# A change to a kernel

A Trainium2 kernel in raw Bass. Each change is traced through the code before it is run; then its result is given, and at the end why.

## The inputs

From the reference program:

~~~python
kernel_name = 'mk_vit_tower_cls_d1_tok_img768_r4_3d304e'
~~~

The reference program's inputs, by name, type and shape:

~~~text
x: float32 [128, 224, 224, 3]
cls_tok: float32 [1, 1, 192]
L0_tok_W: float32 [3840, 192]
L0_tok_b: float32 [192]
L0_attn_Wq: float32 [192, 192]
L0_attn_Wk: float32 [192, 192]
L0_attn_Wv: float32 [192, 192]
L0_attn_Wo: float32 [192, 192]
L0_attn_anchor_w: float32 [6, 32, 6]
L0_attn_anchors: float32 [6, 6]
L0_attn_lam: float32 [6]
L0_ffn_weight_t: int8 [192, 192]
L0_ffn_bias: float32 [192]
~~~

## The kernel

This version passes the check below. Parts that the changes do not touch are left out, as marked.

~~~python
from contextlib import ExitStack
import concourse.bass as bass
from concourse import mybir
F32 = mybir.dt.float32
F32R = mybir.dt.float32r
BF16 = mybir.dt.bfloat16
I8 = mybir.dt.int8
ALU = mybir.AluOpType
ACT = mybir.ActivationFunctionType
AX_X = mybir.AxisListType.X
B, IMG, CH = 128, 224, 3
PT = 16
G = IMG // PT
HR = PT // 2
D = 192
H, HD = 6, 32
HG = H // 2
NTOK = G * G + 1
TP = NTOK + 1
TC = TP // 2
DC = D // 2
DA = 128
DB = D - DA
# ... lines 24 to 29 left out
ACT_INV = 50.0
EFF = 0.02 * 0.01
MAGIC = 12582912.0
GROUPS = 5
INTERIOR, LEFT, RIGHT = range(3)
Q, K, V, O = range(4)
class At:
    def __init__(self, k, r, mod):
        self.k, self.r, self.mod = k, r, mod
    def plus(self, j):
        return At(self.k, self.r + j, self.mod)
# ... lines 41 to 49 left out
    def within(self, count):
        return not self.fixed or 0 <= self.n < count
    def reuses(self, slots):
        return not self.fixed or self.n >= slots
    def count(self, per, more):
        return self.k * (self.mod * per) + (self.r * per + more)
    def landed(self, per):
        return (self.k + (self.r // self.mod + 1)) * per
    def before(self, per):
        return (self.k + self.r // self.mod) * per
def vit_block(nc, x, cls_tok, tok_w, tok_b, wq, wk, wv, wo, anchor_w, anchors, lam, ffn_w, ffn_b, out):
# ... lines 61 to 63 left out
    with ExitStack() as ctx:
        def sb(name, shape, dt=F32, where=ctx):
            return where.enter_context(nc.sbuf_tensor(name, shape, dt))
        def sem(name):
            return ctx.enter_context(nc.semaphore(name))
        banks = [ctx.enter_context(nc.psum_tensor(f"bank{i}", [128, 512], F32)) for i in range(6)]
        o_bank = ctx.enter_context(nc.psum_tensor("o_bank", [128, 2, 512], F32))
# ... lines 71 to 75 left out
        wo_hi = sb("wo_hi", [DC, 2, D], F32R)
        wo_lo = sb("wo_lo", [DC, 2, D], F32R)
        ffn_w_bf = sb("ffn_w_bf", [DC, 2, D], BF16)
# ... lines 79 to 98 left out
def build_tokens(nc, s):
    (ctx, tokens, sb, sem, banks, ident, wa_hi, wa_lo, wb, wb_rest, wo_hi, wo_lo, ffn_w_bf, ffn_bias, minus_half,
     h_dram, xn_dram, x_rows) = (
        s[n] for n in ("ctx", "tokens", "sb", "sem", "banks", "ident", "wa_hi", "wa_lo", "wb", "wb_rest", "wo_hi",
# ... lines 103 to 128 left out
    with ExitStack() as setup:
# ... lines 130 to 144 left out
        SETS = ((0, 0), (0, 1), (1, 0))
        EDGE = (1, 1)
        bias = slice(DB, DB + 1)
# ... lines 148 to 159 left out
        with nc.Block() as block:
            @block.sync
            def _(sp):
                def load(dst, src, landed=small_landed):
                    sp.dma_start(dst, src).then_inc(landed, 16)
# ... lines 165 to 177 left out
                sp.dma_start(x_t[:, 0, :], x_rows[0]).then_inc(x_landed[0], 16)
                load(tok_bias[:], s["tok_b"].rearrange("(o n) -> o n", o=1).broadcast_to([B, D]), biases_landed)
                load(ffn_bias[:], s["ffn_b"].rearrange("(o n) -> o n", o=1).broadcast_to([TC, D]), biases_landed)
                sp.wait_ge(biases_landed, 32)
            @block.gpsimd
            def _(pool):
# ... lines 184 to 192 left out
                nc.gpsimd.tensor_tensor(edge_sum[:, 0, :], w[0], w[2], ALU.add).then_inc(edge_made, 1)
                nc.gpsimd.tensor_tensor(edge_sum[:, 1, :], w[0], w[4], ALU.add).then_inc(edge_made, 1)
                nc.gpsimd.tensor_scalar(edge_sum[:, 2, :], w[4], m_left[:, 0:1], None, ALU.mult).then_inc(edge_made, 1)
                nc.gpsimd.tensor_scalar(edge_sum[:, 3, :], w[2], m_right[:, 0:1], None, ALU.mult).then_inc(edge_made, 1)
                pool.wait_ge(edge_made, 4)
                for col, (a, b) in ((INTERIOR, (edge_sum[:, 0, :], w[4])),
                                    (LEFT, (edge_sum[:, 0, :], edge_sum[:, 2, :])),
                                    (RIGHT, (edge_sum[:, 1, :], edge_sum[:, 3, :]))):
                    nc.gpsimd.tensor_tensor(edge[:, col, :], a, b, ALU.add).then_inc(edge_full, 1)
# ... lines 202 to 207 left out
                for col in range(3):
                    hi, lo = parts(rh, part, col)
# ... lines 210 to 213 left out
            def _(pe):
                pe.wait_ge(ident_made, 2)
                pe.wait_ge(small_landed, 16 * (7 + 4))
                for i in range(4):
                    for ic in range(2):
                        for oc in range(2):
                            rows = slice(ic * DA, (ic + 1) * DA) if i != O else slice(ic * DC, (ic + 1) * DC)
# ... lines 221 to 224 left out
            def _(act):
                def high(src, dst, done, **scale):
                    nc.scalar.activation(dst, src, ACT.Copy, **scale).then_inc(done, 1)
                def high_parts(n):
                    for col in range(3):
                        act.wait_ge(full_made, 3 * n + col + 1)
                        hi, lo = parts(*SETS[n], col)
# ... lines 232 to 242 left out
                for col in range(3):
                    act.wait_ge(edge_full, col + 1)
                    hi, lo = parts(*EDGE, col)
# ... lines 246 to 248 left out
            def _(dve):
                dve.wait_ge(ident_made, 2)
                diag = ident[:, :].rearrange("p (a b) -> p a b", b=PT)
                for mask, cols in ((m_right, slice(0, HR)), (m_left, slice(HR, PT))):
                    nc.vector.tensor_reduce(out=mask[:], in_=diag[:, :, cols], axis=mybir.AxisListType.XY,
                                            op=ALU.add).then_inc(masks_made, 1)
                dve.wait_ge(masks_made, 2)
                def complete(n, summed):
                    def add(j, a, b):
                        nc.vector.tensor_tensor(total[j], a, b, ALU.add).then_inc(crops_summed, 1)
# ... lines 259 to 276 left out
                    nc.vector.tensor_tensor(out[INTERIOR], total[2], right_kept, ALU.add).then_inc(full_made, 1)
                    nc.vector.scalar_tensor_tensor(out=out[LEFT], in0=right_kept, scalar=m_left[:, 0:1],
                                                   in1=total[2], op0=ALU.mult, op1=ALU.add).then_inc(full_made, 1)
                    nc.vector.scalar_tensor_tensor(out=out[RIGHT], in0=left_kept, scalar=m_right[:, 0:1],
                                                   in1=total[3], op0=ALU.mult, op1=ALU.add).then_inc(full_made, 1)
                    return summed
                def low_parts(n):
                    for col in range(3):
                        dve.wait_ge(high_copied, 3 * n + col + 1)
                        hi, lo = parts(*SETS[n], col)
# ... lines 287 to 302 left out
                for i in (Q, K, V):
                    src, hi = weight(i, 0, wa_hi, 0, DA)
                    low(weight(i, 0, wa_lo, 0, DA)[1], src, hi, i)
                    src, hi = weight(i, 1, wb, DB, 2 * DB)
# ... lines 307 to 312 left out
                nc.vector.tensor_reduce(out=kb_row[bias], in_=aw_row[bias], axis=AX_X, op=ALU.add).then_inc(bias_step, 1)
                dve.wait_ge(bias_step, 2)
                nc.vector.tensor_tensor(kb_row[bias], kb_row[bias], lam_row[bias].unsqueeze(2).broadcast_to([1, H, HD]),
                                        ALU.mult).then_inc(bias_step, 1)
# ... lines 317 to 320 left out
                nc.vector.tensor_copy(grouped(wb_rest[bias, K, :]), key_bias).then_inc(bias_step, 1)
                dve.wait_ge(bias_step, 4)
                nc.vector.tensor_tensor(grouped(wb_rest[BIAS_LO:BIAS_LO + 1, K, :]), key_bias,
                                        grouped(wb_rest[bias, K, :]).bitcast(F32), ALU.subtract).then_inc(bias_step, 1)
# ... lines 325 to 343 left out
    def rows(eng, step):
        for t in range(2):
            step(At(0, t, 2))
        with eng.Fori(1, G // 2 - 1) as k:
            for r in range(2):
                step(At(k, r, 2))
        for t in range(G - 2, G):
            step(At(0, t, 2))
# ... lines 352 to 354 left out
    with nc.Block() as block:
        @block.sync
        def _(sp):
            def step(t):
                if t.fixed and t.n == 0:
                    return
                if t.fixed and t.n == 1:
                    sp.wait_ge(cls_landed, 16)
                if t.reuses(2):
                    sp.wait_ge(reordered, t.count(G, -G))
                sp.dma_start(x_t[:, t.slot, :], x_rows[t.n]).then_inc(x_landed[t.slot], 16)
            rows(sp, step)
        @block.tensor
        def _(pe):
            def embed(t, j):
# ... lines 370 to 375 left out
                acc = token_bank(p)
# ... lines 377 to 406 left out
        def _(act):
# ... lines 408 to 417 left out
            def step(t):
                act.wait_ge(x_landed[t.slot], t.landed(16))
# ... lines 420 to 436 left out
        def _(dve):
            nc.vector.memset(h_t[:, 1, G, :], 0.0).then_inc(zeros_made, 1)
            def token_low(t, j):
                dve.wait_ge(embedded, t.count(G, j + 1))
                nc.vector.tensor_tensor(low_sum[:, j % 2, :], token_bank(j % 2)[:, D:2 * D], tok_bias[:],
                                        ALU.add).then_inc(low_made, 1)
            def token(t, j):
                if j == 0 and not (t.fixed and t.n < 2):
                    dve.wait_ge(h_stored[t.slot], t.before(16))
                    dve.wait_ge(ln_step, t.count(LN_PER, -LN_PER))
                dve.wait_ge(low_made, t.count(G, j + 1))
                nc.vector.tensor_tensor(h_t[:, t.slot, j, :], token_bank(j % 2)[:, 0:D], low_sum[:, j % 2, :],
                                        ALU.add).then_inc(h_made, 1)
            def measure(t, j):
                dve.wait_ge(h_made, t.count(G, j + 1))
                nc.vector.bn_stats(stats[:, t.slot, j, :], h_t[:, t.slot, j, :]).then_inc(stats_made, 1)
            def step(t):
                for j in range(G):
# ... lines 455 to 461 left out
                    for rh in range(2):
                        hi = xt_hi[:, p, 3 * rh:3 * rh + 3, :].bitcast(F32)
# ... lines 464 to 484 left out
        def _(pool):
            pool.dma_start(h_t[:, 0, G, :], s["cls_tok"][0, 0:1, :].broadcast_to([B, D])).then_inc(cls_landed, 16)
            pool.wait_ge(zeros_made, 1)
            pool.dma_start(h_dram[:, NTOK, :], h_t[:, 1, G, :]).then_inc(pads_stored, 16)
            pool.dma_start(xn_dram[:, NTOK, :], h_t[:, 1, G, :]).then_inc(pads_stored, 16)
            def step(t):
                if t.fixed and t.n == G - 1:
                    return
                first = t.fixed and t.n == 0
                T = G + 1 if first else G
                p = t.slot
                pool.wait_ge(stats_made, t.count(G, G))
                st = stats[:, p, 0:T, :]
                v = [ln[:, p, i, 0:T] for i in range(8)]
                at = [0]
                def link(ins):
                    at[0] += 1
                    ins.then_inc(ln_step, 1)
                    pool.wait_ge(ln_step, t.count(LN_PER, at[0]))
# ... lines 504 to 508 left out
                for j in range(T):
                    last = nc.gpsimd.tensor_scalar(xn_t[:, j, :], h_t[:, p, j, :], ln[:, p, 7, j:j + 1],
                                                   ln[:, p, 6, j:j + 1], ALU.add, ALU.mult)
# ... lines 512 to 514 left out
                if first:
# ... lines 516 to 520 left out
            rows(pool, step)
# ... lines 522 to 526 left out
def build_attention(nc, s):
    (ctx, attention, sb, sem, banks, ident, wa_hi, wa_lo, wb, wb_rest, wo_hi, wo_lo, ffn_w_bf, ffn_bias, minus_half,
     h_dram, xn_dram, out) = (
        s[n] for n in ("ctx", "attention", "sb", "sem", "banks", "ident", "wa_hi", "wa_lo", "wb", "wb_rest", "wo_hi",
                       "wo_lo", "ffn_w_bf", "ffn_bias", "minus_half", "h_dram", "xn_dram", "out"))
    h_t, xn_t, stats, ln, o_bank = (s[n] for n in ("h_t", "xn_t", "stats", "ln", "o_bank"))
    NS = 3
    ST = 3 * HD
    HP = H // 2
    TW = 64
    OR = TW + HD + 1
# ... lines 538 to 540 left out
    x_hi = tile("x_hi", [DA, NS, 2, TP], F32R)
    x_lo = tile("x_lo", [DA, NS, 2, TP], F32R)
    q_hi = tile("q_hi", [DC, NS, 2, TP], F32R)
    q_lo = tile("q_lo", [DC, NS, 2, TP], F32R)
    k_hi = tile("k_hi", [DC, NS, 2, TP], F32R)
    k_lo = tile("k_lo", [DC, NS, 2, TP], F32R)
    q_st = tile("q_st", [ST + 2, NS, H, TP], F32R)
    k_st = tile("k_st", [ST + 2, NS, H, TP], F32R)
    vals = tile("vals", [TC, NS, 2, H, TW])
    neg_max = tile("neg_max", [TC, NS, 2, H])
    max_parts = tile("max_parts", [TC, NS, 2, 2 * H], F32R)
    max_rows = tile("max_rows", [2 * H, NS, TP], F32R)
    probs = tile("probs", [TC, NS, H, 2, TP])
    o_t = tile("o_t", [OR, NS, HP, TP])
    inv_sum = tile("inv_sum", [TC, NS, 2, H])
    att = tile("att", [TC, NS, 2, D])
    a_hi = tile("a_hi", [DC, NS, 2, TP], F32R)
    a_lo = tile("a_lo", [DC, NS, 2, TP], F32R)
    h_in = tile("h_in", [TC, NS, 2, D])
    h1 = tile("h1", [TC, NS, 2, D])
    hb = tile("hb", [TC, NS, 2, D])
    st2 = tile("st2", [TC, NS, 2, 6])
    ln2 = tile("ln2", [TC, NS, 9, 2])
    qx = tile("qx", [TC, NS, 2, D])
    qx_t = tile("qx_t", [DC, NS, 2, TP], BF16)
    y = tile("y", [TC, NS, 2, D])
    S_BANK, T_BANK, MISC = banks[0:2], banks[2], banks[3:6]
    def wide(bank, parts):
        return bank[0:parts, 0:2 * TP].rearrange("p (a n) -> p a n", a=2)
    def rows(bank):
        return bank[0:TC, 0:2 * D].rearrange("p (a n) -> p a n", a=2)
    xn_landed = [sem(f"xn_landed{i}") for i in range(NS)]
    h_landed = [sem(f"h_landed{i}") for i in range(NS)]
    stacked = [sem(f"stacked{i}") for i in range(NS)]
    max_landed = [sem(f"max_landed{i}") for i in range(NS)]
    y_stored = [sem(f"y_stored{i}") for i in range(NS)]
# ... lines 577 to 580 left out
    xt_done, qp_done, kp_done, vp_done, scored, mt_done = map(sem, (
        "xt_done", "qp_done", "kp_done", "vp_done", "scored", "mt_done"))
    st_done, av_done, back_done, at_done, op_done, qt_done, ff_done = map(sem, (
        "st_done", "av_done", "back_done", "at_done", "op_done", "qt_done", "ff_done"))
    xhi_done, qhi_done, khi_done, v_done, exp_done, mrow_done, ot_done, ahi_done, qxt_done = map(sem, (
        "xhi_done", "qhi_done", "khi_done", "v_done", "exp_done", "mrow_done", "ot_done", "ahi_done", "qxt_done"))
    xlo_done, qlo_done, klo_done, max_done, mpart_done, alo_done = map(sem, (
        "xlo_done", "qlo_done", "klo_done", "max_done", "mpart_done", "alo_done"))
    sum_done, norm_done, h1_done, st2_done, quant_done, y_done = map(sem, (
        "sum_done", "norm_done", "h1_done", "st2_done", "quant_done", "y_done"))
    ln2_step, hb_done, passed = sem("ln2_step"), sem("hb_done"), sem("passed2")
# ... lines 592 to 605 stand in the diff
        def _(sp):
            def stack(n, dst, row, src):
                sp.dma_start(dst[row * HD:(row + 1) * HD, n.slot, :, :].bitcast(F32), src[:, n.slot, :, :].bitcast(F32))\
                    .then_inc(stacked[n.slot], 16)
            def load_xn(n):
                if n.reuses(NS):
                    sp.wait_ge(xt_done, n.count(1, 1 - NS))
                by_chunk = xn_dram[n.n].rearrange("(c p) d -> p c d", p=TC)
# ... lines 614 to 620 stand in the diff
                    load_xn(ahead)
                if b.within(B):
                    if b.reuses(NS):
                        sp.wait_ge(h1_done, b.count(1, 1 - NS))
                    sp.dma_start(h_in[:, b.slot, :, :], h_dram[b.n].rearrange("(c p) d -> p c d", p=TC))\
                        .then_inc(h_landed[b.slot], 16)
                if d.within(B):
                    sp.wait_ge(qhi_done, d.count(1, 1))
                    stack(d, q_st, 0, q_hi)
                    stack(d, q_st, 1, q_hi)
                    sp.wait_ge(qlo_done, d.count(1, 1))
                    stack(d, q_st, 2, q_lo)
                    sp.wait_ge(khi_done, d.count(1, 1))
                    stack(d, k_st, 0, k_hi)
                    stack(d, k_st, 2, k_hi)
                    sp.wait_ge(klo_done, d.count(1, 1))
                    stack(d, k_st, 1, k_lo)
# ... lines 638 to 647 stand in the diff
            sp.wait_ge(last_row_stored, 32)
            images(sp, step)
            for n in range(B - NS, B):
                sp.wait_ge(y_stored[n % NS], 32 * (n // NS + 1))
        @block.tensor
        def _(pe):
            def turn(bank, src, n, width):
                for ic in range(2):
                    for c in range(2):
                        last = pe.transpose(bank[0:width, ic * TP + c * TC:ic * TP + (c + 1) * TC],
                                            src[:, n.slot, c, ic * width:(ic + 1) * width], ident[0:TC, 0:TC])
                return last
# ... lines 660 to 664 left out
            def project_wide(bank, n, w):
                for g in range(2):
                    pairs = products(n, w, slice(g * DC, (g + 1) * DC), slice(0, TP))
                    for i, (weights, inputs) in enumerate(pairs):
                        last = pe.matmul(bank[0:DC, g * TP:(g + 1) * TP], weights, inputs, start=i == 0,
                                         stop=i == len(pairs) - 1)
                return last
            def project_values(bank, n):
                for c in range(2):
                    pairs = products(n, V, slice(0, D), slice(c * TC, (c + 1) * TC))
                    for i, (weights, inputs) in enumerate(pairs):
# ... lines 676 to 689 stand in the diff
                    pe.wait_ge(stacked[n.slot], n.landed(96))
                if n.reuses(1) or h >= 2:
                    pe.wait_ge(max_done, n.count(H, h - 1))
                for c in range(2):
                    last = pe.matmul(S_BANK[h % 2][0:TC, c * TP:(c + 1) * TP],
                                     q_st[0:ST, n.slot, h, c * TC:(c + 1) * TC], k_st[0:ST, n.slot, h, :],
                                     start=True, stop=True)
                last.then_inc(scored, 1)
            def score_t(n, h):
                if h == 0:
                    pe.wait_ge(max_landed[n.slot], n.landed(16))
                if n.reuses(1) or h >= 1:
                    pe.wait_ge(exp_done, n.count(H, h))
                for c in range(2):
                    last = pe.matmul(T_BANK[0:TC, c * TP:(c + 1) * TP],
                                     k_st[:, n.slot, h, c * TC:(c + 1) * TC], q_st[:, n.slot, h, :],
                                     start=True, stop=True)
                last.then_inc(st_done, 1)
            def attend(n):
                pe.wait_ge(exp_done, n.count(H, H))
                pe.wait_ge(v_done, n.count(1, 1))
                if n.reuses(1):
                    pe.wait_ge(norm_done, n.count(1, 0))
                for p in range(HP):
                    for kc in range(2):
                        kk = TC if kc == 0 else NTOK - TC
                        for half in range(2):
                            h = 2 * p + half
                            last = pe.matmul(o_bank[half * TW:(half + 1) * TW, p // 2, (p % 2) * TP:(p % 2 + 1) * TP],
                                             vals[0:kk, n.slot, kc, h, :], probs[0:kk, n.slot, h, kc, :],
                                             start=kc == 0, stop=kc == 1)
                last.then_inc(av_done, 1)
            def turn_back(n):
                pe.wait_ge(ot_done, n.count(2, 2))
                for c in range(2):
                    for p in range(HP):
                        last = pe.transpose(o_bank[0:TC, c, 2 * TW * p:2 * TW * p + OR],
# ... lines 727 to 794 stand in the diff
                    pe.wait_ge(xn_landed[f.slot], f.landed(32))
                    if has_d:
# ... lines 797 to 823 stand in the diff
                    last.then_inc(mt_done, 1)
            pe.wait_ge(consts, 4)
            images(pe, step)
        @block.scalar
        def _(act):
            def copy(dst, src, done, **affine):
                nc.scalar.activation(dst, src, ACT.Copy, **affine).then_inc(done, 1)
            def exps(n, h):
                act.wait_ge(st_done, n.count(H, h + 1))
                if h == 0 and n.reuses(NS):
# ... lines 834 to 848 stand in the diff
                        act.wait_ge(back_done, c.count(1, 1 - NS))
                    copy(o_t[:, c.slot, 0:2, :], o_bank[0:OR, 0, 0:2 * TP].rearrange("p (a n) -> p a n", a=2), ot_done)
# ... lines 851 to 873 stand in the diff
                    if f.reuses(NS):
                        act.wait_ge(vp_done, f.count(1, 1 - NS))
# ... lines 876 to 892 stand in the diff
            def low_part(dst, bank, hi, done):
                nc.vector.tensor_tensor(dst, wide(bank, DC), hi.bitcast(F32), ALU.subtract).then_inc(done, 1)
            def maxima(n, h):
                dve.wait_ge(scored, n.count(H, h + 1))
                if h == 0 and n.reuses(NS):
                    dve.wait_ge(mpart_done, n.count(2, 2 - 2 * NS))
# ... lines 899 to 906 stand in the diff
                if has_d:
                    dve.wait_ge(qhi_done, d.count(1, 1))
# ... lines 909 to 922 stand in the diff
                    inv = inv_sum[:, c.slot, :, :]
                    nc.vector.reciprocal(inv, heads[:, :, :, HD]).then_inc(sum_done, 1)
                    dve.wait_ge(sum_done, c.count(1, 1))
                    if c.reuses(NS):
                        dve.wait_ge(at_done, c.count(1, 1 - NS))
                    nc.vector.tensor_tensor(att[:, c.slot, :, :].rearrange("p c (h d) -> p c h d", h=H),
# ... lines 929 to 956 stand in the diff
                        dve.wait_ge(mt_done, a.count(1, 1 - NS))
                    nc.vector.tensor_copy(max_parts[:, a.slot, :, 0:H], neg_max[:, a.slot, :, :]).then_inc(mpart_done, 1)
                    dve.wait_ge(mpart_done, a.count(2, 1))
                    nc.vector.tensor_tensor(max_parts[:, a.slot, :, H:2 * H], neg_max[:, a.slot, :, :],
                                            max_parts[:, a.slot, :, 0:H].bitcast(F32),
                                            ALU.subtract).then_inc(mpart_done, 1)
                if has_f:
                    dve.wait_ge(xhi_done, f.count(1, 1))
                    if f.reuses(NS):
                        dve.wait_ge(vp_done, f.count(1, 1 - NS))
                    for ic, rows_in in enumerate((DA, DB)):
                        last = nc.vector.tensor_tensor(x_lo[0:rows_in, f.slot, ic, :], wide(MISC[2], rows_in)[:, ic, :],
# ... lines 969 to 983 stand in the diff
            nc.vector.memset(vals[:, :, :, :, HD:HD + 1], 1.0).then_inc(consts, 1)
            dve.wait_ge(last_row_ln, 9)
            for j in range(G):
                nc.vector.tensor_scalar(xn_t[:, j, :], h_t[:, LAST, j, :], ln[:, LAST, 7, j:j + 1],
                                        ln[:, LAST, 6, j:j + 1], ALU.add, ALU.mult).then_inc(last_row_xn, 1)
            nc.vector.memset(k_st[ST:ST + 2, :, :, :].bitcast(F32), 1.0).then_inc(consts, 1)
            nc.vector.memset(x_lo[DB:BIAS_LO + 1, :, 1, :].bitcast(F32), 1.0).then_inc(consts, 1)
            images(dve, step)
# ... lines 992 to 1019 stand in the diff
                made[0] += 1
                ins.then_inc(last_row_ln, 1)
                pool.wait_ge(last_row_ln, made[0])
            norm_factors(nc, link_last, stats[:, LAST, 0:G, :], [ln[:, LAST, i, 0:G] for i in range(8)],
                         minus_half[:, 0:G])
            images(pool, step)
_INS = ["x", "cls_tok", "L0_tok_W", "L0_tok_b", "L0_attn_Wq", "L0_attn_Wk", "L0_attn_Wv", "L0_attn_Wo",
        "L0_attn_anchor_w", "L0_attn_anchors", "L0_attn_lam", "L0_ffn_weight_t", "L0_ffn_bias"]
_OUTS = [((B, NTOK, D), "float32")]
# ... lines 1029 to 1047 left out
~~~

## The check

Each version is built for the chip and then run in the instruction-level simulator with its race detector on. The run must end, and the outputs must be finite and agree with the reference within bounds. A version can fail by a data race, a semaphore race, a deadlock, NaN or inf, wrong values, a read of memory that it has not written, or a refusal by the build. The simulator fills memory that was never written with NaN and refuses most reads of bytes that still belong to an earlier tile.

## Change 1, to the kernel above

~~~diff
--- before.py
+++ after.py
@@ -592,14 +592,14 @@
     LN2_PER = 11
     LAST = (G - 1) % 2
     def images(eng, step):
-        first, last = 2 * NS, B - 2 - NS
+        first, last = 3 * NS, B - 2 - NS
         assert (last - first) % NS == 0
         for i in range(-3, first):
             step(At(0, i, NS))
-        with eng.Fori(2, last // NS) as k:
+        with eng.Fori(3, last // NS) as k:
             for r in range(NS):
                 step(At(k, r, NS))
-        for i in range(last, B + 3):
+        for i in range(last, B + 4):
             step(At(0, i, NS))
     with nc.Block() as block:
         @block.sync
@@ -614,7 +614,7 @@
                 sp.dma_start(xn_in[:, n.slot, :, 0:D], by_chunk).then_inc(xn_landed[n.slot], 16)
                 sp.dma_start(xn_in[:, n.slot, :, D:DA + 2 * DB], by_chunk[:, :, DA:D]).then_inc(xn_landed[n.slot], 16)
             def step(i):
-                f, d, a, b, g, ahead = i.plus(3), i.plus(2), i.plus(1), i, i.plus(-3), i.plus(4)
+                f, d, a, b, k, ahead = i.plus(3), i.plus(2), i.plus(1), i, i.plus(-4), i.plus(4)
                 if i.fixed and i.n == -3:
                     load_xn(f)
                 if ahead.within(B):
@@ -638,10 +638,10 @@
                 if a.within(B):
                     sp.wait_ge(mrow_done, a.count(1, 1))
                     sp.dma_start(q_st[ST:ST + 2, a.slot, :, :].bitcast(F32), max_rows[:, a.slot, :].bitcast(F32)).then_inc(max_landed[a.slot], 16)
-                if g.within(B):
-                    sp.wait_ge(y_done, g.count(1, 1))
-                    sp.dma_start(out[g.n, 0:TC, :], y[:, g.slot, 0, :]).then_inc(y_stored[g.slot], 16)
-                    sp.dma_start(out[g.n, TC:NTOK, :], y[0:NTOK - TC, g.slot, 1, :]).then_inc(y_stored[g.slot], 16)
+                if k.within(B):
+                    sp.wait_ge(y_done, k.count(1, 1))
+                    sp.dma_start(out[k.n, 0:TC, :], y[:, k.slot, 0, :]).then_inc(y_stored[k.slot], 16)
+                    sp.dma_start(out[k.n, TC:NTOK, :], y[0:NTOK - TC, k.slot, 1, :]).then_inc(y_stored[k.slot], 16)
             sp.dma_start(h_dram[:, (G - 1) * G + 1:NTOK, :], h_t[:, LAST, 0:G, :]).then_inc(last_row_stored, 16)
             sp.wait_ge(last_row_xn, G)
             sp.dma_start(xn_dram[:, (G - 1) * G + 1:NTOK, :], xn_t[:, 0:G, :]).then_inc(last_row_stored, 16)
@@ -676,14 +676,15 @@
                         last = pe.matmul(bank[0:TC, c * D:(c + 1) * D], inputs, weights, start=i == 0,
                                          stop=i == len(pairs) - 1)
                 return last
-            def project_output(bank, n, c):
-                acc = bank[0:TC, c * D:(c + 1) * D]
-                for ic in range(2):
-                    hi = a_hi[:, n.slot, ic, c * TC:(c + 1) * TC]
-                    lo = a_lo[:, n.slot, ic, c * TC:(c + 1) * TC]
-                    pe.matmul(acc, hi, wo_hi[:, ic, :], start=ic == 0, stop=False)
-                    pe.matmul(acc, hi, wo_lo[:, ic, :], start=False, stop=False)
-                    last = pe.matmul(acc, lo, wo_hi[:, ic, :], start=False, stop=ic == 1)
+            def project_output(bank, n):
+                for c in range(2):
+                    acc = bank[0:TC, c * D:(c + 1) * D]
+                    for ic in range(2):
+                        hi = a_hi[:, n.slot, ic, c * TC:(c + 1) * TC]
+                        lo = a_lo[:, n.slot, ic, c * TC:(c + 1) * TC]
+                        pe.matmul(acc, hi, wo_hi[:, ic, :], start=ic == 0, stop=False)
+                        pe.matmul(acc, hi, wo_lo[:, ic, :], start=False, stop=False)
+                        last = pe.matmul(acc, lo, wo_hi[:, ic, :], start=False, stop=ic == 1)
                 return last
             def score(n, h):
                 if h == 0:
@@ -727,68 +728,61 @@
                                             o_t[:, n.slot, p, c * TC:(c + 1) * TC], ident[0:OR, 0:OR])
                 last.then_inc(back_done, 1)
             def step(i):
-                f, d, a, b, c, e, g = (i.plus(j) for j in (3, 2, 1, 0, -1, -2, -3))
-                has_f, has_d, has_a, has_b, has_c, has_e, has_g = (n.within(B) for n in (f, d, a, b, c, e, g))
+                f, d, a, b, c, e, g, k = (i.plus(j) for j in (3, 2, 1, 0, -1, -2, -3, -4))
+                has_f, has_d, has_a, has_b, has_c, has_e, has_g, has_k = (
+                    n.within(B) for n in (f, d, a, b, c, e, g, k))
                 if has_a:
                     score(a, 0)
-                if has_c:
-                    score_t(c, 5)
-                if has_a:
                     score(a, 1)
                 if has_d:
                     pe.wait_ge(xhi_done, d.count(1, 1))
                     pe.wait_ge(xlo_done, d.count(1, 1))
-                    if has_g:
-                        pe.wait_ge(qxt_done, g.count(1, 1))
+                    if has_e:
+                        pe.wait_ge(ahi_done, e.count(1, 1))
+                        pe.wait_ge(alo_done, e.count(1, 1))
                     elif d.plus(-1).within(B):
                         pe.wait_ge(qhi_done, d.count(1, 0))
                         pe.wait_ge(qlo_done, d.count(1, 0))
                     project_wide(MISC[0], d, Q).then_inc(qp_done, 1)
-                if has_g:
-                    pe.wait_ge(qxt_done, g.count(1, 1))
-                    if has_e:
-                        pe.wait_ge(h1_done, e.count(1, 1))
-                    elif g.plus(-1).within(B):
-                        pe.wait_ge(y_done, g.count(1, 0))
+                if has_c:
+                    score_t(c, 5)
+                if has_d:
+                    project_wide(MISC[2], d, K).then_inc(kp_done, 1)
+                if has_a:
+                    score(a, 2)
+                if has_k:
+                    pe.wait_ge(qxt_done, k.count(1, 1))
+                    if has_b:
+                        pe.wait_ge(v_done, b.count(1, 1))
+                    elif k.plus(-1).within(B):
+                        pe.wait_ge(y_done, k.count(1, 0))
                     for cc in range(2):
                         for ic in range(2):
                             last = pe.matmul(MISC[1][0:TC, cc * D:(cc + 1) * D],
-                                             qx_t[:, g.slot, ic, cc * TC:(cc + 1) * TC], ffn_w_bf[:, ic, :],
+                                             qx_t[:, k.slot, ic, cc * TC:(cc + 1) * TC], ffn_w_bf[:, ic, :],
                                              start=ic == 0, stop=ic == 1)
                     last.then_inc(ff_done, 1)
                 if has_c:
                     if has_b:
                         pe.wait_ge(mrow_done, b.count(1, 1))
+                    if has_k:
+                        pe.wait_ge(qxt_done, k.count(1, 1))
                     attend(c)
                 if has_b:
                     score_t(b, 0)
-                if has_c:
-                    turn_back(c)
-                if has_a:
-                    score(a, 2)
-                if has_d:
-                    project_wide(MISC[2], d, K).then_inc(kp_done, 1)
+                if has_a:
+                    score(a, 3)
+                if has_e:
+                    pe.wait_ge(ahi_done, e.count(1, 1))
+                    pe.wait_ge(alo_done, e.count(1, 1))
+                    if has_d:
+                        pe.wait_ge(qhi_done, d.count(1, 1))
+                        pe.wait_ge(qlo_done, d.count(1, 1))
+                    project_output(MISC[0], e).then_inc(op_done, 1)
                 if has_b:
                     score_t(b, 1)
                 if has_c:
-                    pe.wait_ge(norm_done, c.count(1, 1))
-                    if has_d:
-                        pe.wait_ge(qhi_done, d.count(1, 1))
-                        pe.wait_ge(qlo_done, d.count(1, 1))
-                    elif has_g:
-                        pe.wait_ge(qxt_done, g.count(1, 1))
-                    turn(MISC[0], att, c, DC).then_inc(at_done, 1)
-                if has_a:
-                    score(a, 3)
-                    if has_g:
-                        pe.wait_ge(y_done, g.count(1, 1))
-                    elif has_e:
-                        pe.wait_ge(h1_done, e.count(1, 1))
-                    elif has_b:
-                        pe.wait_ge(v_done, b.count(1, 1))
-                    project_values(MISC[1], a).then_inc(vp_done, 1)
-                if has_b:
-                    score_t(b, 2)
+                    turn_back(c)
                 if has_a:
                     score(a, 4)
                 if has_f:
@@ -797,27 +791,37 @@
                         pe.wait_ge(khi_done, d.count(1, 1))
                         pe.wait_ge(klo_done, d.count(1, 1))
                     turn(MISC[2], xn_in, f, DA).then_inc(xt_done, 1)
+                if has_b:
+                    score_t(b, 2)
                 if has_c:
-                    pe.wait_ge(ahi_done, c.count(1, 1))
-                    pe.wait_ge(alo_done, c.count(1, 1))
-                    if has_a:
-                        pe.wait_ge(v_done, a.count(1, 1))
-                    elif has_g:
-                        pe.wait_ge(y_done, g.count(1, 1))
-                    project_output(MISC[1], c, 0)
+                    pe.wait_ge(norm_done, c.count(1, 1))
+                    if has_e:
+                        pe.wait_ge(h1_done, e.count(1, 1))
+                    elif has_d:
+                        pe.wait_ge(qhi_done, d.count(1, 1))
+                        pe.wait_ge(qlo_done, d.count(1, 1))
+                    turn(MISC[0], att, c, DC).then_inc(at_done, 1)
+                if has_a:
+                    score(a, 5)
+                if has_g:
+                    pe.wait_ge(quant_done, g.count(2, 2))
+                    if has_c:
+                        pe.wait_ge(norm_done, c.count(1, 1))
+                    turn(o_bank[:, 1, :], qx, g, DC).then_inc(qt_done, 1)
                 if has_b:
                     score_t(b, 3)
                 if has_a:
-                    score(a, 5)
-                if has_c:
-                    project_output(MISC[1], c, 1).then_inc(op_done, 1)
+                    if has_k:
+                        pe.wait_ge(y_done, k.count(1, 1))
+                    elif has_b:
+                        pe.wait_ge(v_done, b.count(1, 1))
+                    project_values(MISC[1], a).then_inc(vp_done, 1)
                 if has_b:
                     score_t(b, 4)
-                if has_e:
-                    pe.wait_ge(quant_done, e.count(2, 2))
-                    turn(MISC[0], qx, e, DC).then_inc(qt_done, 1)
                 if has_a:
                     pe.wait_ge(mpart_done, a.count(2, 2))
+                    if not has_c and has_b:
+                        pe.wait_ge(mrow_done, b.count(1, 1))
                     for cc in range(2):
                         last = pe.transpose(o_bank[0:2 * H, 0, cc * TC:(cc + 1) * TC],
                                             max_parts[:, a.slot, cc, :].bitcast(F32), ident[0:TC, 0:TC])
@@ -834,15 +838,19 @@
                     act.wait_ge(av_done, n.count(1, 1 - NS))
                 nc.scalar.activation(probs[:, n.slot, h, :, :], wide(T_BANK, TC), ACT.Exp).then_inc(exp_done, 1)
             def step(i):
-                f, d, a, b, c, e, g = (i.plus(j) for j in (3, 2, 1, 0, -1, -2, -3))
-                has_f, has_d, has_a, has_b, has_c, has_e, has_g = (n.within(B) for n in (f, d, a, b, c, e, g))
-                if has_c:
-                    exps(c, 5)
+                f, d, a, b, c, e, g, k = (i.plus(j) for j in (3, 2, 1, 0, -1, -2, -3, -4))
+                has_f, has_d, has_a, has_b, has_c, has_e, has_g, has_k = (
+                    n.within(B) for n in (f, d, a, b, c, e, g, k))
                 if has_d:
                     act.wait_ge(qp_done, d.count(1, 1))
                     if d.reuses(NS):
                         act.wait_ge(stacked[d.slot], d.before(96))
                     copy(q_hi[:, d.slot, :, :], wide(MISC[0], DC), qhi_done)
+                if has_c:
+                    exps(c, 5)
+                if has_d:
+                    act.wait_ge(kp_done, d.count(1, 1))
+                    copy(k_hi[:, d.slot, :, :], wide(MISC[2], DC), khi_done)
                 if has_c:
                     act.wait_ge(av_done, c.count(1, 1))
                     if c.reuses(NS):
@@ -851,23 +859,7 @@
                     copy(o_t[:, c.slot, 2, :], o_bank[0:OR, 1, 0:TP], ot_done)
                 if has_b:
                     exps(b, 0)
-                if has_d:
-                    act.wait_ge(kp_done, d.count(1, 1))
-                    copy(k_hi[:, d.slot, :, :], wide(MISC[2], DC), khi_done)
-                if has_b:
                     exps(b, 1)
-                if has_c:
-                    act.wait_ge(at_done, c.count(1, 1))
-                    if c.reuses(NS):
-                        act.wait_ge(op_done, c.count(1, 1 - NS))
-                    copy(a_hi[:, c.slot, :, :], wide(MISC[0], DC), ahi_done)
-                if has_a:
-                    act.wait_ge(vp_done, a.count(1, 1))
-                    if a.reuses(NS):
-                        act.wait_ge(av_done, a.count(1, 1 - NS))
-                    copy(vals[:, a.slot, :, :, 0:HD],
-                         MISC[1][0:TC, 0:2 * D].rearrange("p (c h d) -> p c h d", c=2, h=H), v_done)
-                if has_b:
                     exps(b, 2)
                 if has_f:
                     act.wait_ge(xt_done, f.count(1, 1))
@@ -876,17 +868,30 @@
                     copy(x_hi[:, f.slot, :, :], wide(MISC[2], DA), xhi_done)
                 if has_b:
                     exps(b, 3)
+                if has_c:
+                    act.wait_ge(at_done, c.count(1, 1))
+                    if c.reuses(NS):
+                        act.wait_ge(op_done, c.count(1, 1 - NS))
+                    copy(a_hi[:, c.slot, :, :], wide(MISC[0], DC), ahi_done)
+                if has_b:
                     exps(b, 4)
+                if has_g:
+                    act.wait_ge(qt_done, g.count(1, 1))
+                    if g.reuses(NS):
+                        act.wait_ge(ff_done, g.count(1, 1 - NS))
+                    copy(qx_t[:, g.slot, :, :], o_bank[0:DC, 1, 0:2 * TP].rearrange("p (a n) -> p a n", a=2), qxt_done,
+                         bias=-MAGIC)
                 if has_a:
                     act.wait_ge(mt_done, a.count(1, 1))
                     if a.reuses(NS):
                         act.wait_ge(max_landed[a.slot], a.before(16))
                     copy(max_rows[:, a.slot, :], o_bank[0:2 * H, 0, 0:TP], mrow_done)
-                if has_e:
-                    act.wait_ge(qt_done, e.count(1, 1))
-                    if e.reuses(NS):
-                        act.wait_ge(ff_done, e.count(1, 1 - NS))
-                    copy(qx_t[:, e.slot, :, :], wide(MISC[0], DC), qxt_done, bias=-MAGIC)
+                if has_a:
+                    act.wait_ge(vp_done, a.count(1, 1))
+                    if a.reuses(NS):
+                        act.wait_ge(av_done, a.count(1, 1 - NS))
+                    copy(vals[:, a.slot, :, :, 0:HD],
+                         MISC[1][0:TC, 0:2 * D].rearrange("p (c h d) -> p c h d", c=2, h=H), v_done)
             images(act, step)
         @block.vector
         def _(dve):
@@ -899,8 +904,9 @@
                 nc.vector.tensor_reduce(out=neg_max[:, n.slot, :, h], in_=wide(S_BANK[h % 2], TC)[:, :, 0:NTOK],
                                         axis=AX_X, op=ALU.max, negate=True).then_inc(max_done, 1)
             def step(i):
-                f, d, a, b, c, e, g = (i.plus(j) for j in (3, 2, 1, 0, -1, -2, -3))
-                has_f, has_d, has_a, has_b, has_c, has_e, has_g = (n.within(B) for n in (f, d, a, b, c, e, g))
+                f, d, a, b, c, e, g, k = (i.plus(j) for j in (3, 2, 1, 0, -1, -2, -3, -4))
+                has_f, has_d, has_a, has_b, has_c, has_e, has_g, has_k = (
+                    n.within(B) for n in (f, d, a, b, c, e, g, k))
                 if has_a:
                     maxima(a, 0)
                     maxima(a, 1)
@@ -909,14 +915,35 @@
                     if d.reuses(NS):
                         dve.wait_ge(stacked[d.slot], d.before(96))
                     low_part(q_lo[:, d.slot, :, :], MISC[0], q_hi[:, d.slot, :, :], qlo_done)
+                if has_a:
+                    maxima(a, 2)
+                if has_d:
+                    dve.wait_ge(khi_done, d.count(1, 1))
+                    low_part(k_lo[:, d.slot, :, :], MISC[2], k_hi[:, d.slot, :, :], klo_done)
+                if has_k:
+                    dve.wait_ge(ff_done, k.count(1, 1))
+                    dve.wait_ge(hb_done, k.count(1, 1))
+                    if k.reuses(NS):
+                        dve.wait_ge(y_stored[k.slot], k.before(32))
+                    nc.vector.scalar_tensor_tensor(out=y[:, k.slot, :, :], in0=rows(MISC[1]), scalar=EFF,
+                                                   in1=hb[:, k.slot, :, :], op0=ALU.mult, op1=ALU.add)\
+                        .then_inc(y_done, 1)
                 if has_g:
-                    dve.wait_ge(ff_done, g.count(1, 1))
-                    dve.wait_ge(hb_done, g.count(1, 1))
-                    if g.reuses(NS):
-                        dve.wait_ge(y_stored[g.slot], g.before(32))
-                    nc.vector.scalar_tensor_tensor(out=y[:, g.slot, :, :], in0=rows(MISC[1]), scalar=EFF,
-                                                   in1=hb[:, g.slot, :, :], op0=ALU.mult, op1=ALU.add)\
-                        .then_inc(y_done, 1)
+                    dve.wait_ge(ln2_step, g.count(LN2_PER, LN2_PER))
+                    nc.vector.tensor_scalar(qx[:, g.slot, :, :], qx[:, g.slot, :, :], ACT_INV, MAGIC, ALU.mult,
+                                            ALU.add).then_inc(quant_done, 1)
+                    dve.wait_ge(quant_done, g.count(2, 1))
+                    nc.vector.tensor_scalar(qx[:, g.slot, :, :], qx[:, g.slot, :, :], MAGIC + 127.0, MAGIC - 128.0,
+                                            ALU.min, ALU.max).then_inc(quant_done, 1)
+                if has_a:
+                    maxima(a, 3)
+                if has_e:
+                    dve.wait_ge(op_done, e.count(1, 1))
+                    dve.wait_ge(h_landed[e.slot], e.landed(16))
+                    if e.reuses(NS):
+                        dve.wait_ge(hb_done, e.count(1, 1 - NS))
+                    nc.vector.tensor_tensor(h1[:, e.slot, :, :], rows(MISC[0]), h_in[:, e.slot, :, :],
+                                            ALU.add).then_inc(h1_done, 1)
                 if has_c:
                     dve.wait_ge(back_done, c.count(1, 1))
                     heads = o_bank[0:TC, :, 0:H * TW].rearrange("p c (h w) -> p c h w", w=TW)
@@ -929,28 +956,7 @@
                                             heads[:, :, :, 0:HD], inv.unsqueeze(3).broadcast_to([TC, 2, H, HD]),
                                             ALU.mult).then_inc(norm_done, 1)
                 if has_a:
-                    maxima(a, 2)
-                if has_e:
-                    dve.wait_ge(ln2_step, e.count(LN2_PER, LN2_PER))
-                    nc.vector.tensor_scalar(qx[:, e.slot, :, :], qx[:, e.slot, :, :], ACT_INV, MAGIC, ALU.mult,
-                                            ALU.add).then_inc(quant_done, 1)
-                if has_d:
-                    dve.wait_ge(khi_done, d.count(1, 1))
-                    low_part(k_lo[:, d.slot, :, :], MISC[2], k_hi[:, d.slot, :, :], klo_done)
-                if has_a:
-                    maxima(a, 3)
-                if has_c:
-                    dve.wait_ge(ahi_done, c.count(1, 1))
-                    if c.reuses(NS):
-                        dve.wait_ge(op_done, c.count(1, 1 - NS))
-                    low_part(a_lo[:, c.slot, :, :], MISC[0], a_hi[:, c.slot, :, :], alo_done)
-                if has_a:
                     maxima(a, 4)
-                if has_e:
-                    dve.wait_ge(quant_done, e.count(2, 1))
-                    nc.vector.tensor_scalar(qx[:, e.slot, :, :], qx[:, e.slot, :, :], MAGIC + 127.0, MAGIC - 128.0,
-                                            ALU.min, ALU.max).then_inc(quant_done, 1)
-                if has_a:
                     maxima(a, 5)
                     dve.wait_ge(max_done, a.count(H, H))
                     if a.reuses(NS):
@@ -969,15 +975,14 @@
                                                        x_hi[0:rows_in, f.slot, ic, :].bitcast(F32), ALU.subtract)
                     last.then_inc(xlo_done, 1)
                 if has_c:
-                    dve.wait_ge(op_done, c.count(1, 1))
-                    dve.wait_ge(h_landed[c.slot], c.landed(16))
+                    dve.wait_ge(ahi_done, c.count(1, 1))
                     if c.reuses(NS):
-                        dve.wait_ge(hb_done, c.count(1, 1 - NS))
-                    nc.vector.tensor_tensor(h1[:, c.slot, :, :], rows(MISC[1]), h_in[:, c.slot, :, :],
-                                            ALU.add).then_inc(h1_done, 1)
-                    dve.wait_ge(h1_done, c.count(1, 1))
+                        dve.wait_ge(op_done, c.count(1, 1 - NS))
+                    low_part(a_lo[:, c.slot, :, :], MISC[0], a_hi[:, c.slot, :, :], alo_done)
+                if has_e:
+                    dve.wait_ge(h1_done, e.count(1, 1))
                     for cc in range(2):
-                        last = nc.vector.bn_stats(st2[:, c.slot, cc, :], h1[:, c.slot, cc, :])
+                        last = nc.vector.bn_stats(st2[:, e.slot, cc, :], h1[:, e.slot, cc, :])
                     last.then_inc(st2_done, 1)
             nc.vector.memset(vals[:], 0.0).then_inc(consts, 1)
             dve.wait_ge(consts, 1)
@@ -992,28 +997,28 @@
         @block.gpsimd
         def _(pool):
             def step(i):
-                c = i.plus(-1)
-                if not c.within(B):
+                e = i.plus(-2)
+                if not e.within(B):
                     return
-                pool.wait_ge(st2_done, c.count(1, 1))
-                st = st2[:, c.slot, :, :]
-                v = [ln2[:, c.slot, j, :] for j in range(9)]
+                pool.wait_ge(st2_done, e.count(1, 1))
+                st = st2[:, e.slot, :, :]
+                v = [ln2[:, e.slot, j, :] for j in range(9)]
                 at = [0]
                 def link(ins):
                     at[0] += 1
                     ins.then_inc(ln2_step, 1)
-                    pool.wait_ge(ln2_step, c.count(LN2_PER, at[0]))
+                    pool.wait_ge(ln2_step, e.count(LN2_PER, at[0]))
                     pool.sem_inc(passed, 1)
                 norm_factors(nc, link, st, v, minus_half[0:TC, 0:2])
-                if c.reuses(NS):
-                    pool.wait_ge(qt_done, c.count(1, 1 - NS))
+                if e.reuses(NS):
+                    pool.wait_ge(qt_done, e.count(1, 1 - NS))
                     pool.sem_inc(passed, 1)
                 for cc in range(2):
-                    nc.gpsimd.tensor_scalar(qx[:, c.slot, cc, :], h1[:, c.slot, cc, :], v[7][:, cc:cc + 1],
+                    nc.gpsimd.tensor_scalar(qx[:, e.slot, cc, :], h1[:, e.slot, cc, :], v[7][:, cc:cc + 1],
                                             v[6][:, cc:cc + 1], ALU.add, ALU.mult).then_inc(ln2_step, 1)
-                if c.reuses(NS):
-                    pool.wait_ge(y_done, c.count(1, 1 - NS))
-                nc.gpsimd.tensor_tensor(hb[:, c.slot, :, :], h1[:, c.slot, :, :],
+                if e.reuses(NS):
+                    pool.wait_ge(y_done, e.count(1, 1 - NS))
+                nc.gpsimd.tensor_tensor(hb[:, e.slot, :, :], h1[:, e.slot, :, :],
                                         ffn_bias[:].unsqueeze(1).broadcast_to([TC, 2, D]), ALU.add).then_inc(hb_done, 1)
             made = [0]
             def link_last(ins):
~~~

### Trace

1. The diff in order.
 - `images`: first becomes 9, `Fori(3, ...)`, tail to `B + 4`.
 - SP: y store moves from i-3 to k = i-4 (`y`, `y_done`, `y_stored`).
 - PE: `project_output` does both halves. The Q projection moves ahead of `score_t(c, 5)`, and K moves up. ff uses k. Output projection of e goes to MISC[0]. The qx turn of g goes to `o_bank[:, 1, :]`. Values move late.
 - ACT: the copies are reordered, with `q_hi` before `exps(c, 5)`; `qx_t` is read from o_bank.
 - DVE: y for k, quantisation for g, h1 and bn_stats for e, all reordered.
 - Pool: LN2 for e = i-2.

2. Loop bounds. B = 128 and NS = 3, so first = 9, last = 123, and 114 % 3 = 0. Fixed trips run -3..8, loop trips 9..122, and the tail 123..131. At i = 9, k = 5 is already a reuse; at i = 122, ahead = 126 stays below 128. At i = 131, k = 127, so the last y is stored. The bounds hold.

3. Does MISC[0] have an unguarded overwrite? The order per trip is Q(d), output(e), att turn(c).
 - Q waits `ahi_done` and `alo_done` of e, which was c one trip earlier.
 - Output waits those and `qhi_done`/`qlo_done` of d.
 - The turn waits `h1_done` of e, or the q pair at i = 1, where e = -1 and d = 3.
 - In the tail at i = 129, output(127) waits ahi/alo of 127.
 Each reader is waited for.

4. MISC[1] alternates ff(k) and values(a). ff waits `v_done` of b, the previous trip's a, or y of k-1. Values wait `y_done` of k or `v_done` of b. At i = 128, k = 124 falls to `y_done` of 123. MISC[2] has K(d) behind `xhi_done`/`xlo_done` of d, and turn(f) behind `khi_done`/`klo_done` of d. Both banks close.

5. o_bank bank 1 has a new writer, `turn(o_bank[:, 1, :], qx, g, DC)`. Width is 2*198 = 396 columns on 96 partitions, inside 512. It waits `norm_done` of c, the last reader of the heads. The next trip's attend waits `qxt_done` of k, which is this g. Past the last c, ff(k) waits `qxt_done` before the next turn. Bank 0: the max transposes follow `norm_done` of c, and attend waits `mrow_done` of b. At i = 0, with no c, the added `mrow_done(b)` covers image 0. Closed.

6. Slots in the LN2 chain.
 - h_in of image i waits `h1_done` of i-3, produced on trip i-1.
 - hb for e waits `y_done` of e-3 = i-5, trip i-1.
 - qx for e waits `qt_done` of i-5, trip i-2.
 - qx_t for g waits `ff_done` of i-6, trip i-2.
 - a_hi/a_lo for c wait `op_done` of i-4, trip i-2.
 Three slots suffice under these waits.

7. Can the new orders block for ever? ACT's A1 `q_hi` needs Q, and `exps(c, 5)` needs the following `score_t`. `ot` needs attend, which needs those exps and last trip's norm. DVE norm follows h1(e), whose output projection needs only q_hi/q_lo of the same trip and last trip's ahi/alo. The quant wait on `ln2_step` of g concerns pool work begun after trip i-1's bn_stats. PE's max transpose needs maxima 4 and 5, both issued before it. No cycle appears.

8. The moved Q projection is now examined against SP, whose stack runs on its result. The slot is (i+2) % 3 = (i-1) % 3, the slot of c. Before, PE ran `score_t(c, 5)`, then `score(a, 1)`, then `project_wide(MISC[0], d, Q)`. Now it runs Q(d) with `.then_inc(qp_done, 1)`, and only then `score_t(c, 5)`.

9. Who reads and writes those bytes? `score_t(c, 5)` reads `q_st[:, n.slot, h, :]` with h = 5. SP does
 `sp.wait_ge(qhi_done, d.count(1, 1))`, `stack(d, q_st, 0, q_hi)`, `stack(d, q_st, 1, q_hi)`,
 and writes `dst[row * HD:(row + 1) * HD, n.slot, :, :]`, all six heads. At i = 1, d = 3 and c = 0: both use slot 0, rows 0..63 for the first two stacks, head 5 included. At i = 9, d = 11 and c = 8, slot 2. At i = 125, d = 127 and c = 124, slot 1.

10. Does anything hold the DMA until the read ends? `qhi_done` follows ACT's copy, which waits `qp_done`, posted by Q(d). The Trainium skill says matmuls complete in program order on TensorE, so formerly Q's completion implied that `score_t(c, 5)` had finished. Now the score comes later and Q's increment says nothing of it. ACT also copies q_hi before `exps(c, 5)`, so ACT order does not supply the edge.

11. Could another SP wait supply it? On trip i SP waits `xt_done` of i+1 and `h1_done` of i-3. Its earlier waits included `mrow_done` of i and `y_done` of i-5. None follows `score_t(i-1, 5)`, which runs on PE's trip i. `stack` has no wait of its own, and no `st_done` or `exp_done` wait appears on SP. ACT's `stacked[d.slot]` before-wait concerns the old stack finishing, not PE's reading it. `qlo_done` for the third q stack follows `qhi_done` alone, so row block 2 is equally unordered. The k stacks are safe: `khi_done` follows K(d), which PE issues after `score_t(c, 5)`.

12. Timing may let the matmul finish before the DMA lands. That is not ordering: `score_t(c, 5)` also waits for `exp_done` of head 4, so it can be delayed while q_hi goes ahead. The race detector should see a DMA write and a TensorE read of the same q_st bytes with no chain between them, first at i = 1 in a fixed trip.

13. The banks, slots and progress checks close. The remaining fault is the unordered overwrite of q_st by image d while head 5 of image c is still to be read, present on each trip from i = 1 to 125. Wrong scores would be a consequence, but the unordered accesses come first. The forecast is a data race.

Verdict before the run: it fails with a data race (chance of passing: 4 in 100).

### Result

The version failed with a data race.

~~~text
RaceCondition: Single-core race (core 0)
WRITE(q_st) without proper synchronization with prior op READ(q_st) which is PE instruction #3694, but this WRITE is only synchronized with PE instructions through #3692. The current op is SDMA packets on HWDGE queue of SP (qSPDynamicHW) engines 0,1,2,3,4,5,6,7,8,9,10,11,12,13,14,15 (#65 on engine 0).
Prior Instruction I-4848 :  PE Matmult out=[dt.float32@bank2_set+198:[[512, 99], [1, 198]]] in=[dt.float32r@q_st_set+990:[[3564, 98], [1, 198]], dt.float32r@k_st_set+1089:[[3564, 98], [1, 99]]] start_tensor_calc=True stop_tensor_calc=True tile_size=(128, 128) tile_position=(0, 0)  update:S[st_done]++1
Current Instruction I-4273 :  SP DMACopy wait:S[qhi_done]>=4 out=[dt.float32@q_st_set:[[3564, 32], [396, 3], [1, 396]]] in=[dt.float32@q_hi_set:[[1188, 96], [1, 1], [1, 396]]] queue=qSPDynamicHW mode=Copy oob_is_err=True cce_op=AluOpType.bypass single_packet=False ant_dge_precooked=False  update:S[stacked0]+=16
~~~

## Trying a fix

Steps 8 to 11 found this fault. The message's current DMACopy waits `qhi_done>=4`, hence d = 3, slot 0. Its prior matmult reads `q_st` at 990, which is head 5, and writes bank2 from 198. That is the second half of `score_t(c, 5)`, with c = 0.

~~~diff
--- before.py
+++ after.py
@@ -626,4 +626,6 @@
                         .then_inc(h_landed[b.slot], 16)
                 if d.within(B):
+                    if d.reuses(NS):
+                        sp.wait_ge(st_done, d.count(H, H - NS * H))
                     sp.wait_ge(qhi_done, d.count(1, 1))
                     stack(d, q_st, 0, q_hi)
~~~

For d = 3 the new count is 18 + 6 - 18 = 6, the end of head 5 of image 0; in general it is 6 * (d - 2). SP then holds all three q stacks. PE reaches that score without this trip's stacks, so no cycle appears, and later `st_done` increments follow in PE order. The main risk is a second race hidden among the many reordered bank and slot uses; their printed waits recount as closed. Chance of passing: 86 in 100.

The patched version passed the check.

The run confirms that the `st_done` wait closes the race in the simulator, and the bank and slot risk did not show there; the patched version was not run on a chip. The patch cures the fault: SP holds the three q stacks until the read ends. It gives up starting them beside that read, but keeps the early Q(d) and `q_hi` copy. Issuing `score_t(c, 5)` before Q(d) on PE would also mend it, at the cost of that reordering.

## Why change 1 failed

The Trainium skill's overview states the deciding rule: engines synchronise only through semaphores, and unsynced access to the same memory is a real hazard. Before the change two orders protected these lines: `score_t(c, 5)` before Q(d) on PE, and `exps(c, 5)` before the `q_hi` copy on ACT. On a chip, head 5 could read the newer queries if the DMA lands first; this was not run.

The trace in hindsight. The forecast was right, and steps 8 to 10 decided it.

Step 7 is incomplete in "whose output projection needs only `q_hi`/`q_lo` of the same trip and last trip's ahi/alo". These are its own waits, but it also stands behind `attend(c)`, `score_t(b, 0)` and `score(a, 3)` on PE's queue. `score(a, 3)` needs only the maxima of heads 0 and 1, which DVE runs before h1(e), and the other two wait for no DVE work of this trip that stands after h1(e), so the finding of no cycle holds.

Step 11 is false in "`qlo_done` for the third q stack follows `qhi_done` alone". DVE's queue puts `maxima(a, 0)` and `maxima(a, 1)` ahead of that low part, and it also waits `stacked[d.slot]`, already active for d = 3. None of these follows `score_t(c, 5)`, so the conclusion for row block 2 holds.

Step 12 is false in "so it can be delayed while q_hi goes ahead". The exponential of head 4 of image c is `exps(b, 4)` of the trip before, which stands ahead of the `q_hi` copy on ACT's strict FIFO queue, so that wait cannot hold the score back past `q_hi`. The missing edge is from the read itself to the DMA, so the forecast stands.

The patched version keeps both new orders, Q(d) before `score_t(c, 5)` and `q_hi` before `exps(c, 5)`. Its pass therefore supports in the simulator the bank and slot findings of steps 3 to 6, and step 7's finding that the new orders do not block.

To carry over. When a producer is moved ahead of another instruction on its queue, check whether its semaphore also told another engine or a DMA's queue that the overtaken instruction had finished with bytes about to be rewritten, and whether a consumer engine's queue order or another wait ahead of the rewrite still carries that edge.
